# A change to a kernel

A Trainium2 kernel in raw Bass. Each change is traced through the code before it is run; then its result is given, and at the end why.

## The inputs

The reference program's inputs, by name, type and shape:

~~~text
x: float32 [1, 2048, 256]
ctx_1024: float32 [1, 1601, 256]
_lenS2: int32 [1]
L0_xattn_ln_g: float32 [256]
L0_xattn_ln_b: float32 [256]
L0_xattn_Wq: float32 [256, 1024]
L0_xattn_bq: float32 [1024]
L0_xattn_Wk: float32 [256, 1024]
L0_xattn_bk: float32 [1024]
L0_xattn_Wv: float32 [256, 1024]
L0_xattn_bv: float32 [1024]
L0_xattn_Wo: float32 [1024, 256]
L0_xattn_bo: float32 [256]
L0_ffn_gate_w: float32 [8, 256]
L0_ffn_w1: float32 [8, 512, 256]
L0_ffn_w2: float32 [8, 256, 512]
L0_ffn_w3: float32 [8, 512, 256]
~~~

## The kernel

This version passes the check below. Parts that the changes do not touch are left out, as marked.

~~~python
from contextlib import ExitStack
import concourse.bass as bass
from concourse import mybir
P = 128
F32 = mybir.dt.float32
BF16 = mybir.dt.bfloat16
I32 = mybir.dt.int32
U32 = mybir.dt.uint32
ALU = mybir.AluOpType
ACT = mybir.ActivationFunctionType
AX_X = mybir.AxisListType.X
S, D, H, HD = 2048, 256, 16, 64
L = 1601
E, FF = 8, 512
EPS = 1e-5
DT = D // P
KT = -(-L // P)
LP = KT * P
ST = S // P
PAIRS = H // 2
QC = 512
CH = S // QC
QT = QC // P
VW = 2 * HD + 1
BLOCKS = 2 * CH
LAG = 2
PRING = 4
QK_UNITS = 8
FT = FF // P
WC = 2 * DT * FF + FT * D
# ... lines 31 to 36 stand in the diff
class Plan:
    def __init__(self, kt):
        self.kt = kt
        self.gsize = [2] * (kt // 2) + [1] * (kt % 2)
        self.groups = len(self.gsize)
# ... lines 42 to 45 left out
        self.units = QK_UNITS + self.v_units
# ... lines 47 to 63 left out
    def parts_of(self, s):
        i, m = divmod(s, self.groups)
        ahead, at = (2, m - self.groups + 2) if m >= self.groups - 2 else (1, m + 2)
# ... lines 67 to 96 left out
def need(eng, sem, index, per, count, least=0):
    if isinstance(index, int):
        if per * index + count > 0:
            eng.wait_ge(sem, per * index + count)
    else:
        assert per * least + count > 0
# ... lines 103 to 108 stand in the diff
    with ExitStack() as whole:
        def sem(name):
            return whole.enter_context(nc.semaphore(name))
        def maker(stack):
            def sb(name, shape, dt=F32):
                return stack.enter_context(nc.sbuf_tensor(name, shape, dt))
# ... lines 115 to 117 left out
        sb, _ = maker(whole)
# ... lines 119 to 121 left out
        ident_b = sb("ident_b", [P, P], BF16)
        eps_col = sb("eps_col", [P, 1])
# ... lines 124 to 146 stand in the diff
        experts(nc, sem, maker, locals())
def prepare(nc, sem, maker, have):
    x, ctx_in, length, g, b = (have[k] for k in ("x", "ctx_in", "length", "g", "b"))
    rope, keypos, consts, cst = (have[k] for k in ("rope", "keypos", "consts", "cst"))
    zeros = have["zeros"]
    wo, bo, w_pairs, b_pairs, bv_cols, wo32, bob = (have[k] for k in (
        "wo", "bo", "w_pairs", "b_pairs", "bv_cols", "wo32", "bob"))
    w32, w_hi, w_lo, bqk, w_loaded, w_hi_made, w_lo_made = (have[k] for k in (
        "w32", "w_hi", "w_lo", "bqk", "w_loaded", "w_hi_made", "w_lo_made"))
    XH, XL, CHI, CLO, ropeq, ropek, invalid, validc, ident_b, eps_col, ident = (have[k] for k in (
        "XH", "XL", "CHI", "CLO", "ropeq", "ropek", "invalid", "validc", "ident_b", "eps_col", "ident"))
    NT = KT + ST
    with ExitStack() as ctx:
        sb, pb = maker(ctx)
# ... lines 161 to 169 left out
        GN = 4
        groups = [(r, t, min(t + GN, z)) for r, (a, z) in enumerate(rounds) for t in range(a, z, GN)]
        NG = len(groups)
        C_GROUPS = sum(r == 0 for r, _, _ in groups)
        stats = sb("stats", [P, NG, GN, 6])
        mv = sb("mv", [P, NG, GN, 2])
        std = sb("std", [P, NG, GN])
        rstd = sb("rstd", [P, NG, GN])
# ... lines 178 to 191 left out
        wo_loaded, bias_ready = sem("wo_loaded"), sem("bias_ready")
# ... lines 193 to 211 left out
        with nc.Block() as block:
# ... lines 213 to 357 left out
            def _(pe):
# ... lines 359 to 370 left out
                J = H * HD // P
# ... lines 372 to 374 left out
                ins.then_inc(bias_ready, 1)
def attend(nc, sem, maker, have):
    XH, XL, CHI, CLO, ropeq, ropek, invalid, validc, ident_b = (have[k] for k in (
        "XH", "XL", "CHI", "CLO", "ropeq", "ropek", "invalid", "validc", "ident_b"))
    w_pairs, b_pairs, o_dram = (have[k] for k in ("w_pairs", "b_pairs", "o_dram"))
    w32, w_hi, w_lo, bqk, w_loaded, w_hi_made, w_lo_made = (have[k] for k in (
        "w32", "w_hi", "w_lo", "bqk", "w_loaded", "w_hi_made", "w_lo_made"))
# ... lines 382 to 387 stand in the diff
        Q2 = [sb(f"Q2_{a}", [HD + 1, S], BF16) for a in range(2)]
# ... lines 389 to 396 stand in the diff
        by_cos = sb("by_cos", [P, 2, QC])
# ... lines 398 to 412 left out
        pj_ready = sem("pj_ready")
        pj_read_act = sem("pj_read_act")
        swapped = [sem(f"swapped{i}") for i in range(4)]
        cos_done, sin_done, sum_made, turn_done = sem("cos_done"), sem("sin_done"), sem("sum_made"), sem("turn_done")
        key0_made = sem("key0_made")
        qk_hi_made, qk_lo_made = sem("qk_hi_made"), sem("qk_lo_made")
        v_hi_made, v_lo_made = sem("v_hi_made"), sem("v_lo_made")
        q_loaded = [sem("q_loaded0"), sem("q_loaded1")]
        k_loaded = [sem("k_loaded0"), sem("k_loaded1")]
# ... lines 422 to 441 left out
        with nc.Block() as block:
            @block.tensor
            def _(pe):
                def program(pl):
                    def project(pair, u, least=0):
# ... lines 447 to 454 left out
                        if u < QK_UNITS:
                            kind, cols, n = pl.unit_block(u)
                            hi, lo = ((XH, XL), (CHI, CLO))[kind]
                            steps = [(w, z, d) for d in range(DT) for w, z in ((w_hi, hi), (w_hi, lo), (w_lo, hi))]
# ... lines 459 to 741 left out
            def _(pool):
                def program(pl):
# ... lines 744 to 779 left out
                    def slot(p, s, last):
# ... lines 781 to 802 left out
                    pool.tensor_copy(wo_hi[:], wo32[:]).then_inc(wo_hi_made, 1)
                    pool.wait_ge(wo_hi_made, 1)
                    pool.tensor_tensor(wo_lo[:], wo32[:], wo_hi[:], ALU.subtract)
                    for s in range(LAG):
                        slot(0, s, False)
                    body(pair, pool)
                for_key_count(pool, length, program)
# ... lines 810 to 815 stand in the diff
                        for h in range(2):
# ... lines 817 to 819 left out
                    def load_q(pair, a):
                        need(sp, qk_lo_made, pair, QK_UNITS, 4, 0 if isinstance(pair, int) else 1)
                        r = slice(a * HD, (a + 1) * HD)
                        sp.dma_start(Q1[a][0:HD, :], next_hi[0][r, :]).then_inc(q_loaded[a], 16)
                        sp.dma_start(Q1[a][HD:P, :], next_hi[0][r, :]).then_inc(q_loaded[a], 16)
                        sp.dma_start(Q2[a][0:HD, :], next_lo[0][r, :]).then_inc(q_loaded[a], 16)
                    def load_k(pair, a):
# ... lines 827 to 829 left out
                        sp.dma_start(K1[a][0:HD, 0:n], next_hi[1][r, 0:n]).then_inc(k_loaded[a], 16)
                        sp.dma_start(K1[a][HD:P, 0:n], next_lo[1][r, 0:n]).then_inc(k_loaded[a], 16)
                        sp.dma_start(K2[a][0:HD, 0:n], next_hi[1][r, 0:n]).then_inc(k_loaded[a], 16)
# ... lines 833 to 835 left out
                    def clear(p, k):
                        n = p * PAIR_CLEARS + k
                        if k < PAIR_CLEARS and n < CLEARS:
                            sp.dma_start(x_slots[n * P:(n + 1) * P, :], zeros[:]).then_inc(zeroed, 16)
                    def store(p, i):
                        a, c = set_of(i)
                        need(sp, o_made, p, BLOCKS, i + 1 + 2)
                        rows = o_dram[c * QC:(c + 1) * QC, :].rearrange("(t p) d -> p t d", p=P)
                        sp.dma_start(rows[:, :, bass.ds(p * P + a * HD, HD)], o_out[:, i % 2, :, :]).then_inc(o_stored[i % 2], 16)
                    def pair(p, last):
# ... lines 846 to 851 stand in the diff
                                if s == pl.hook_slot(u):
# ... lines 853 to 877 left out
                    for i in range(2):
                        sp.wait_ge(o_stored[i], 16 + 16 * PAIRS * BLOCKS // 2)
                for_key_count(sp, length, program)
def experts(nc, sem, maker, have):
    x, gate, w_exp, o_dram, out, wo_hi, wo_lo, bob = (have[k] for k in (
# ... lines 883 to 894 stand in the diff
        top = sb("top", [P, 4, QT])
        ew = sb("ew", [P, 4, QT])
        chosen = sb("chosen", [P, ST, E], BF16)
        before_b = sb("before_b", [P, P], BF16)
        ones_b = sb("ones_b", [P, P], BF16)
# ... lines 900 to 906 left out
        slot = sb("slot", [P, 2, ST], U32)
        first_low = sb("first_low", [P, 2, QT])
        ew_part = sb("ew_part", [P, 4, QT])
        high_weight = sb("high_weight", [P, ST])
# ... lines 911 to 916 left out
        row_f = sb("row_f", [1, 3, MT])
# ... lines 918 to 924 stand in the diff
def project_out(nc, sem, maker, have):
    x, gate, o_dram, ident, eps_col, x1, yrows, logits, cst, out, x1_stored = (have[k] for k in (
        "x", "gate", "o_dram", "ident", "eps_col", "x1", "yrows", "logits", "cst", "out", "x1_stored"))
    rank8, x_slots, zeroed = (have[k] for k in ("rank8", "x_slots", "zeroed"))
    g8, pick, top, ew, chosen, before_b, ones_b, region, count, filled, tiles, tri = (have[k] for k in (
        "g8", "pick", "top", "ew", "chosen", "before_b", "ones_b", "region", "count", "filled", "tiles", "tri"))
    slot_of, slot_f, slot, first_low, ew_part, high_weight, ended, skipped, owner_f, owner = (have[k] for k in (
        "slot_of", "slot_f", "slot", "first_low", "ew_part", "high_weight", "ended", "skipped", "owner_f", "owner"))
    scatter_f, scatters, row_f, tile_row = (have[k] for k in ("scatter_f", "scatters", "row_f", "tile_row"))
    high_weighted, high_weights_set, scattered_low, scattered_high, owner_made = (have[k] for k in (
        "high_weighted", "high_weights_set", "scattered_low", "scattered_high", "owner_made"))
    at = P + KT + E
    rows_before = cst[:, at:at + P]
    experts_before = cst[:, at + P:at + P + E * E]
    multiples = cst[:, at + P + E * E:at + P + E * E + ST]
# ... lines 940 to 952 stand in the diff
        stats = sb("stats2", [P, 2, 6])
# ... lines 954 to 994 stand in the diff
                                 x1[:, c * QT:(c + 1) * QT, :]).then_inc(x1_stored, 16)
            @block.scalar
            def _(act):
                def load_x(c):
                    act.dma_start(x1[:, c * QT:(c + 1) * QT, :],
# ... lines 1000 to 1012 stand in the diff
                        act.wait_ge(ot_ready, t + 1)
                        if t >= 2:
                            act.wait_ge(wp_ready, t - 1)
                        act.activation(OH[:, t % 2, :, :], ot[t % 2][:].rearrange("p b k c -> p (b k) c"), ACT.Copy).then_inc(oh_made, 1)
                    t = step - 2
                    if 0 <= t < ST:
                        act.wait_ge(mv_made, t + 1)
                        act.activation(std[:, t % 2:t % 2 + 1], mv[:, t % 2, 1:2], ACT.Sqrt, bias=eps_col[:]).then_inc(sd_made, 1)
                    t = step - 4
                    if 0 <= t < ST:
                        act.wait_ge(yt_ready, t + 1)
# ... lines 1024 to 1042 stand in the diff
                def scatter_low(c):
                    if c == 0:
# ... lines 1045 to 1076 stand in the diff
                def then(ins):
                    chain[0] += 1
                    ins.then_inc(picked, 1)
                    dve.wait_ge(picked, chain[0])
                def choose(c):
                    ranks = rank8.unsqueeze(1).to_broadcast([P, QT, E])
                    left = logits[:, batch(c), :]
                    dve.wait_ge(gp_read, QT * (c + 1))
# ... lines 1085 to 1096 left out
                    dve.tensor_tensor(chosen[:, batch(c), :], pick[0][:], pick[1][:], ALU.add).then_inc(chosen_made, 1)
                    dve.tensor_tensor(top[:, 2, :], top[:, 1, :], top[:, 0, :], ALU.subtract).then_inc(routed, 1)
                def place(c):
                    dve.wait_ge(pc_ready, c + 1)
                    dve.tensor_tensor(slot_of[:], pc[:, c * QT * E:(c + 1) * QT * E].rearrange("p (t e) -> p t e", e=E),
                                      region[:].unsqueeze(1).to_broadcast([P, QT, E]), ALU.add).then_inc(pc_read, 1)
                    dve.wait_ge(pc_read, c + 1)
                    for k in range(2):
                        then(dve.tensor_tensor(g8[k][:], slot_of[:], pick[k][:], ALU.mult))
                        then(dve.tensor_reduce(slot_f[:, k, :], g8[k][:], AX_X, ALU.add))
                    then(dve.tensor_tensor(slot_f[:, 2, :], slot_f[:, 0, :], slot_f[:, 1, :], ALU.min))
                    then(dve.tensor_tensor(slot_f[:, 3, :], slot_f[:, 0, :], slot_f[:, 1, :], ALU.max))
                    dve.tensor_copy(slot[:, :, batch(c)], slot_f[:, 2:4, :]).then_inc(slots_made, 1)
                def weights(c):
                    dve.wait_ge(exp_made, c + 1)
                    then(dve.tensor_scalar(ew[:, 1, :], ew[:, 0, :], 1.0, None, ALU.add))
                    then(dve.reciprocal(ew[:, 2, :], ew[:, 1, :]))
                    then(dve.tensor_tensor(ew[:, 3, :], ew[:, 0, :], ew[:, 2, :], ALU.mult))
                    then(dve.tensor_tensor(first_low[:, 0, :], slot_f[:, 0, :], slot_f[:, 1, :], ALU.is_lt))
                    then(dve.tensor_tensor(first_low[:, 1, :], slot_f[:, 0, :], slot_f[:, 1, :], ALU.is_gt))
                    for k, (into, done) in enumerate(((row_weights[:, batch(c)], low_weighted), (high_weight[:, batch(c)], high_weighted))):
                        for m in range(2):
                            then(dve.tensor_tensor(ew_part[:, 2 * k + m, :], ew[:, 2 + m, :], first_low[:, (k + m) % 2, :], ALU.mult))
                        dve.tensor_tensor(into, ew_part[:, 2 * k, :], ew_part[:, 2 * k + 1, :], ALU.add).then_inc(done, 1)
                    dve.wait_ge(high_weighted, c + 1)
                def owners():
# ... lines 1123 to 1142 left out
                    then(dve.tensor_scalar(row_f[:, 2, :], row_f[:, 1, :], float(E * S), None, ALU.min))
                    then(dve.tensor_copy(tile_row[:], row_f[:, 2, :]))
                    then(dve.tensor_scalar(scatter_f[:, 0, :], tile_numbers[0:1, :], tiles[0:1, 2, 0:1], None, ALU.is_ge))
                    then(dve.tensor_scalar(scatter_f[:, 1, :], scatter_f[:, 0, :], 1.0, None, ALU.add))
# ... lines 1147 to 1162 stand in the diff
                        dve.bn_stats(stats[:, t % 2, :], x1[:, t, :]).then_inc(st_made, 1)
                        dve.wait_ge(st_made, t + 1)
                        dve.bn_aggr(mv[:, t % 2, :], stats[:, t % 2, :]).then_inc(mv_made, 1)
                    t = step
                    if t < ST:
                        dve.wait_ge(oh_made, t + 1)
                        dve.tensor_tensor(OL[:, t % 2, :, :], ot[t % 2][:].rearrange("p b k c -> p (b k) c"), OH[:, t % 2, :, :],
                                          ALU.subtract).then_inc(ol_made, 1)
                    t = step - 3
                    if 0 <= t < ST:
# ... lines 1173 to 1187 stand in the diff
                        dve.tensor_copy(logits[:, t, :], gp[:, 0:E]).then_inc(gp_read, 1)
                    if step >= 2 * QT and step % QT == 0:
                        choose(step // QT - 2)
# ... lines 1191 to 1200 stand in the diff
                        pe.matmul(mine, ones_b[:], chosen[:, t:t + 1, :].to_broadcast([P, QT, E]), start=False, stop=False)
                    for t in range(c * QT, (c + 1) * QT - 1):
                        ins = pe.matmul(mine[:, (t + 1 - c * QT) * E:QT * E], ones_b[:],
                                        chosen[:, t:t + 1, :].to_broadcast([P, (c + 1) * QT - 1 - t, E]),
                                        start=False, stop=t == (c + 1) * QT - 2)
                    ins.then_inc(pc_ready, 1)
# ... lines 1207 to 1217 stand in the diff
                        pe.wait_ge(ol_made, t + 1)
# ... lines 1219 to 1236 stand in the diff
                        pe.wait_ge(yf_made, t + 1)
                        if t == 0:
# ... lines 1239 to 1245 stand in the diff
                        ins.then_inc(gp_ready, 1)
                places(CH - 1)
                pe.wait_ge(x1_made, ST - 1)
                for t in range(ST):
# ... lines 1250 to 1256 stand in the diff
        "high_weighted", "high_weights_set", "scattered_low", "scattered_high", "owner_made"))
    W3, W2 = DT * FF, 2 * DT * FF
    TURN = 6
# ... lines 1260 to 1265 stand in the diff
        hid_lo = sb("hid_lo", [P, 2, FF], BF16)
        hT = sb("hT", [P, 2, 2, FT, P], BF16)
        y_out = sb("y_out", [P, TURN, D])
        p1 = pb("p1", [P, FF])
        p3 = pb("p3", [P, FF])
        pxt = pb("pxt", [P, 2, DT, P], BF16)
        pht = [pb(f"pht{i}", [P, 2, FT, P], BF16) for i in range(2)]
        py = [pb(f"py{i}", [P, 512]) for i in range(2)]
# ... lines 1274 to 1280 stand in the diff
        hid_lo_made = sem("hid_lo_made")
# ... lines 1282 to 1286 left out
        row_weights = yrows[:, :, D + 1]
        def body(program, engine):
            program(0, range(1, MT), True)
        with nc.Block() as block:
            @block.sync
            def _(sp):
                def load(i, q=0):
# ... lines 1294 to 1298 left out
                    sp.wait_ge(rows_placed, sp.value_load(scatters[0:1, bass.ds(q * TURN + i, 1)], min_val=1, max_val=2))
                    sp.dma_start(x_in[:, i % TURN, :], x_slots[bass.ds(row, P), :]).then_inc(x_tile[i % TURN], 16)
                def turn(q, tiles_, last):
                    for j in tiles_:
                        if not last or j + TURN < tiles_.stop:
# ... lines 1304 to 1310 stand in the diff
            @block.scalar
            def _(act):
# ... lines 1313 to 1316 left out
                def results(i, q=0):
                    need(act, ht_ready, q, TURN, i + 1)
                    need(act, down_ready, q, TURN, i + 1)
                    act.activation(hT[:, i % 2, 0, :, :], pht[0][:, 0, :, :], ACT.Copy).then_inc(ht_hi_made, 1)
                    need(act, down_ready, q, TURN, i + 1 + 2)
                    need(act, y_stored[i % TURN], q, 16, 16 * (i // TURN))
                    act.activation(y_out[:, i % TURN, :], py[i % 2][:, 0:D], ACT.Identity,
                                   scale=x_in[:, i % TURN, D + 1:D + 2]).then_inc(y_made, 1)
# ... lines 1325 to 1334 left out
            def _(pool):
                def store(i):
                    pool.wait_ge(x_tile[i % TURN], 16 * (i // TURN + 1))
                    pool.wait_ge(y_made, i + 1 + 2)
                    if i >= 1:
                        pool.wait_ge(y_stored[(i - 1) % TURN], 16 * ((i - 1) // TURN + 1))
# ... lines 1341 to 1354 stand in the diff
                for i in range(MT):
                    store(i)
# ... lines 1357 to 1362 stand in the diff
                def hidden(i, q=0):
                    need(dve, silu_made, q, TURN, i + 1)
                    need(dve, up3_ready, q, TURN, i + 1)
                    dve.tensor_tensor(hid[:, i % 2, :], act_s[:, i % 2, :], p3[:], ALU.mult).then_inc(hid_made, 1)
                def low(i, q=0):
                    need(dve, hid_made, q, TURN, i + 1 + 1)
                    dve.tensor_tensor(hid_lo[:, i % 2, :], hid[:, i % 2, :], hi_half(hid[:, i % 2, :])[:, 1::2],
                                      ALU.subtract).then_inc(hid_lo_made, 1)
# ... lines 1371 to 1374 left out
                def turn(q, tiles_, last):
                    for j in tiles_:
                        turn_low(j - 1, q)
                        hidden(j, q)
# ... lines 1379 to 1400 stand in the diff
                    if which == 0:
# ... lines 1402 to 1404 left out
                    steps = [(h, w, d) for d in range(DT) for h, w in ((0, we_hi), (0, we_lo), (1, we_hi))]
                    for n, (h, w, d) in enumerate(steps):
                        at = which * W3 + d * FF
# ... lines 1408 to 1420 left out
                def down(expert, i, q=0):
# ... lines 1422 to 1424 left out
                    for f in range(FT):
                        for n, (h, w) in enumerate(((0, we_hi), (0, we_lo), (1, we_hi))):
                            at = W2 + f * D
# ... lines 1428 to 1431 left out
                def turn(q, tiles_, last):
# ... lines 1433 to 1435 left out
                    for j in tiles_:
# ... lines 1437 to 1442 left out
                        if j + 1 < tiles_.stop:
                            before, mine = mine, owner_of(j + 1)
                pe.sem_inc(down_ready, 2)
# ... lines 1446 to 1451 stand in the diff
                body(turn, pe)
# ... lines 1453 to 1497 left out
~~~

## The check

Each version is built for the chip and then run in the instruction-level simulator with its race detector on. The run must end, and the outputs must be finite and agree with the reference within bounds. A version can fail by a data race, a semaphore race, a deadlock, NaN or inf, wrong values, a read of memory that it has not written, or a refusal by the build. The simulator fills memory that was never written with NaN and refuses most reads of bytes that still belong to an earlier tile.

## Change 1, to the kernel above

~~~diff
--- before.py
+++ after.py
@@ -31,6 +31,8 @@
 MT = (2 * S + E * (P - 1)) // P
 KEY_TILES = (10, 11, 12, 13)
 RW = D + 2
+HALF = WC // 2
+POOL_HALVES, EARLY_HALVES = 12, 14
 SLOT_ROWS = E * S + P
 CLEARS = SLOT_ROWS // P
 PAIR_CLEARS = -(-CLEARS // (PAIRS - 1))
@@ -103,6 +105,24 @@
         eng.wait_ge(sem, index * per + count)
 def hi_half(ap):
     return ap.bitcast(BF16)
+def expert_space(we):
+    words, views, at = we[:].rearrange("p e c -> p (e c)"), {}, 0
+    for name, d, n, dt in (("XH", DT, S, BF16), ("XL", DT, S, BF16), ("CHI", DT, LP, BF16), ("CLO", DT, LP, BF16),
+                           ("ropeq", 2, S, F32), ("ropek", 2, LP, F32), ("invalid", 1, LP, BF16),
+                           ("next_q_hi", 1, S, BF16), ("next_k_hi", 1, LP, BF16),
+                           ("next_q_lo", 1, S, BF16), ("next_k_lo", 1, LP, BF16),
+                           ("w32", 3 * DT, P, F32), ("w_hi", 3 * DT, P, BF16), ("w_lo", 3 * DT, P, BF16),
+                           ("wo32", H * HD // P, D, F32)):
+        size = d * n if dt == F32 else d * n // 2
+        ap = words[:, at:at + size]
+        if dt == BF16:
+            ap = ap.bitcast(BF16)
+        views[name] = ap.rearrange("p (d n) -> p d n", d=d) if d > 1 else ap
+        at += size
+    assert at <= E * WC
+    return views
+def half(w, n):
+    return w[:, n // 2, (n % 2) * HALF:(n % 2 + 1) * HALF]
 def build(nc, x, ctx_in, length, g, b, w_pairs, b_pairs, bv_cols, wo, bo, gate, w_exp, rope, keypos, consts, out):
     o_dram = nc.dram_tensor("attention_out", [S, H * HD], F32, kind="Internal").ap()
     x_slots = nc.dram_tensor("expert_inputs", [SLOT_ROWS, RW], F32, kind="Internal").ap()
@@ -124,23 +144,20 @@
         wo_hi = sb("wo_hi", [P, H * HD // P, D], BF16)
         wo_lo = sb("wo_lo", [P, H * HD // P, D], BF16)
         bob = sb("bob", [P, D])
+        we = sb("we", [P, E, WC])
+        we_pairs = we[:].rearrange("p e c -> p (e c)").bitcast(BF16).rearrange("p (e c h) -> p e c h", e=E, h=2)
+        we_lo, we_hi = we_pairs[:, :, :, 0], we_pairs[:, :, :, 1]
+        we_loaded = [sem(f"we_loaded{e}") for e in range(E)]
+        early = expert_space(we)
         ident = cst[:, 0:P]
         rank8 = cst[:, P + KT:P + KT + 8]
         with ExitStack() as upto_attend:
             sb, _ = maker(upto_attend)
-            XH = sb("XH", [P, DT, S], BF16)
-            XL = sb("XL", [P, DT, S], BF16)
-            CHI = sb("CHI", [P, DT, LP], BF16)
-            CLO = sb("CLO", [P, DT, LP], BF16)
-            ropeq = sb("ropeq", [P, 2, S])
-            ropek = sb("ropek", [P, 2, LP])
-            invalid = sb("invalid", [P, LP], BF16)
+            XH, XL, CHI, CLO, ropeq, ropek, invalid = (early[k] for k in ("XH", "XL", "CHI", "CLO", "ropeq", "ropek", "invalid"))
             validc = sb("validc", [P, KT])
-            w32 = sb("w32", [P, 3, DT, P])
-            w_hi = sb("w_hi", [P, 3, DT, P], BF16)
-            w_lo = sb("w_lo", [P, 3, DT, P], BF16)
+            w32, w_hi, w_lo = (early[k].rearrange("p (k d) n -> p k d n", d=DT) for k in ("w32", "w_hi", "w_lo"))
             bqk = sb("bqk", [P, 2])
-            wo32 = sb("wo32", [P, H * HD // P, D])
+            wo32 = early["wo32"]
             w_loaded, w_hi_made, w_lo_made = sem("w_loaded"), sem("w_hi_made"), sem("w_lo_made")
             prepare(nc, sem, maker, locals())
             attend(nc, sem, maker, locals())
@@ -382,6 +399,7 @@
     length = have["length"].unsqueeze(0)
     wo32, wo_hi, wo_lo = (have[k] for k in ("wo32", "wo_hi", "wo_lo"))
     x_slots, zeros, zeroed = (have[k] for k in ("x_slots", "zeros", "zeroed"))
+    w_exp, we, we_loaded, early = (have[k] for k in ("w_exp", "we", "we_loaded", "early"))
     with ExitStack() as ctx:
         sb, pb = maker(ctx)
         Q1 = [sb(f"Q1_{a}", [P, S], BF16) for a in range(2)]
@@ -389,8 +407,8 @@
         K1 = [sb(f"K1_{a}", [P, LP], BF16) for a in range(2)]
         K2 = [sb(f"K2_{a}", [HD + 1, LP], BF16) for a in range(2)]
         VV = [sb(f"VV_{a}", [P, KT, VW], BF16) for a in range(2)]
-        next_hi = [sb("next_q_hi", [P, S], BF16), sb("next_k_hi", [P, LP], BF16)]
-        next_lo = [sb("next_q_lo", [P, S], BF16), sb("next_k_lo", [P, LP], BF16)]
+        next_hi = [early["next_q_hi"], early["next_k_hi"]]
+        next_lo = [early["next_q_lo"], early["next_k_lo"]]
         next_v = sb("next_v", [P, 2, KT, VW], BF16)
         q32 = sb("q32", [P, 4, QC])
         q32s = sb("q32s", [P, 4, QC])
@@ -810,6 +828,15 @@
             @block.sync
             def _(sp):
                 def program(pl):
+                    def load_expert(e):
+                        if e == 0:
+                            sp.wait_ge(pj_ready, PAIRS * pl.units)
+                            sp.wait_ge(turn_done, PAIRS * QK_UNITS)
+                            sp.wait_ge(qk_lo_made, PAIRS * QK_UNITS)
+                            for a in range(2):
+                                sp.wait_ge(q_loaded[a], 48 * PAIRS)
+                                sp.wait_ge(k_loaded[a], 48 * PAIRS)
+                        sp.dma_start(we[:, e, :], w_exp[e]).then_inc(we_loaded[e], 16)
                     def swap(pair, u, least=0):
                         kind, cols, n = pl.unit_block(u)
                         need(sp, pj_read_act, pair, QK_UNITS, u + 1, least)
@@ -846,6 +873,10 @@
                         for s in range(LAG, BLOCKS * pl.groups + LAG):
                             if s % pl.groups == 1 and s > pl.groups:
                                 store(p, s // pl.groups - 1)
+                            if last and s % pl.groups == 2 and 1 <= s // pl.groups < BLOCKS:
+                                load_expert(s // pl.groups - 1)
+                                if s // pl.groups == BLOCKS - 1:
+                                    load_expert(E - 1)
                             if last:
                                 continue
                             for u in range(QK_UNITS):
@@ -883,12 +914,11 @@
         "x", "gate", "w_exp", "o_dram", "out", "wo_hi", "wo_lo", "bob"))
     ident, ident_b, eps_col, rank8, cst, x_slots, zeroed = (have[k] for k in (
         "ident", "ident_b", "eps_col", "rank8", "cst", "x_slots", "zeroed"))
+    we, we_hi, we_lo, we_loaded = (have[k] for k in ("we", "we_hi", "we_lo", "we_loaded"))
     with ExitStack() as both:
         sb, _ = maker(both)
         x1 = sb("x1", [P, ST, D])
         yrows = sb("yrows", [P, ST, RW])
-        we_hi = sb("we_hi", [P, E, WC], BF16)
-        we_lo = sb("we_lo", [P, E, WC], BF16)
         logits = sb("logits", [P, ST, E])
         g8 = [sb(f"g8_{i}", [P, QT, E]) for i in range(3)]
         pick = [sb(f"pick{i}", [P, QT, E]) for i in range(2)]
@@ -918,7 +948,7 @@
         tile_row = sb("tile_row", [1, MT], I32)
         x1_stored = sem("x1_stored")
         high_weighted, high_weights_set = sem("high_weighted"), sem("high_weights_set")
-        scattered_low, scattered_high = sem("scattered_low"), sem("scattered_high")
+        scattered_low, scattered_high = [sem(f"scattered_low{c}") for c in range(CH)], sem("scattered_high")
         owner_made = sem("owner_made")
         project_out(nc, sem, maker, locals())
         mixture(nc, sem, maker, locals())
@@ -940,13 +970,13 @@
     tile_numbers = cst[:, at + P + E * E + ST:at + P + E * E + ST + MT]
     first_row, partition = multiples, cst[:, P:P + 1]
     row_weights = yrows[:, :, D + 1]
-    w_exp, we_hi, we_lo = (have[k] for k in ("w_exp", "we_hi", "we_lo"))
-    HALF = WC // 2
+    we, we_hi, we_lo, we_loaded = (have[k] for k in ("we", "we_hi", "we_lo", "we_loaded"))
     wo_hi, wo_lo, bob = (have[k] for k in ("wo_hi", "wo_lo", "bob"))
     J = H * HD // P
     with ExitStack() as ctx:
         sb, pb = maker(ctx)
-        o_in = sb("o_in", [P, 2, J * P])
+        OB = 4
+        o_in = sb("o_in", [P, OB, J * P])
         OH = sb("OH", [P, 2, J, P], BF16)
         OL = sb("OL", [P, 2, J, P], BF16)
         gate_sb = sb("gate_sb", [P, DT, E])
@@ -954,41 +984,34 @@
         mv = sb("mv2", [P, 2, 2])
         std = sb("std2", [P, 2])
         rstd = sb("rstd2", [P, 2])
-        normed = sb("normed2", [P, 2, D])
-        WS = 3
-        we32 = sb("we32", [P, WS, HALF])
+        bias_rows = sb("bias_rows", [P, D], BF16)
         YF = sb("YF", [P, 2, DT, P])
         ot = [pb(f"ot{i}", [P, 2, 4, P]) for i in range(2)]
         wp = [pb(f"wp{i}", [P, 512]) for i in range(2)]
         yt = pb("yt", [P, 4, P])
         gp = pb("gp", [P, 512])
-        o_loaded = [sem("o_loaded0"), sem("o_loaded1")]
+        o_loaded = [sem(f"o_loaded{i}") for i in range(OB)]
         x_in_loaded = [sem(f"x_in_loaded{c}") for c in range(CH)]
         gate_loaded = sem("gate_loaded")
-        bias_added = sem("bias_added")
+        bias_high, bias_ready = sem("bias_high"), sem("out_bias_ready")
         ot_ready, oh_made, ol_made = sem("ot_ready"), sem("oh_made"), sem("ol_made")
         wp_ready, x1_made, st_made, mv_made, sd_made, rs_made, nm_made = (sem(n) for n in (
             "wp_ready", "x1_made", "st_made", "mv_made", "sd_made", "rs_made", "nm_made"))
-        yt_ready, yf_made, y_hi_made, y_lo_made, gp_ready, gp_read = (sem(n) for n in (
-            "yt_ready", "yf_made", "y_hi_made", "y_lo_made", "gp_ready", "gp_read"))
-        we_loaded = [sem(f"we_loaded{i}") for i in range(WS)]
-        we_hi_made, we_lo_made = sem("we_hi_made"), sem("we_lo_made")
+        yt_ready, yf_made, gp_ready, gp_read = (sem(n) for n in ("yt_ready", "yf_made", "gp_ready", "gp_read"))
         routed, picked, exp_made, chosen_made, pc_ready, pc_read, counted, slots_made, low_weighted = (sem(n) for n in (
             "routed", "picked", "exp_made", "chosen_made", "pc_ready", "pc_read", "counted", "slots_made", "low_weighted"))
         pc = gp[:, E:E + ST * E]
         counts = wp[0][:, 0:E]
         def batch(c):
             return slice(c * QT, (c + 1) * QT)
-        def half(w, n):
-            return w[:, n // 2, (n % 2) * HALF:(n % 2 + 1) * HALF]
         STEPS = ST + 5
         with nc.Block() as block:
             @block.sync
             def _(sp):
                 for t in range(ST):
-                    if t >= 2:
-                        sp.wait_ge(ot_ready, t - 1)
-                    sp.dma_start(o_in[:, t % 2, :], o_dram[t * P:(t + 1) * P, :]).then_inc(o_loaded[t % 2], 16)
+                    if t >= OB:
+                        sp.wait_ge(ot_ready, t - OB + 1)
+                    sp.dma_start(o_in[:, t % OB, :], o_dram[t * P:(t + 1) * P, :]).then_inc(o_loaded[t % OB], 16)
                 for c in range(CH):
                     sp.wait_ge(x1_made, QT * (c + 1))
                     sp.dma_start(out[0, c * QC:(c + 1) * QC, :].rearrange("(t p) d -> p t d", p=P),
@@ -1000,13 +1023,9 @@
                                   x[0, c * QC:(c + 1) * QC, :].rearrange("(t p) d -> p t d", p=P)).then_inc(x_in_loaded[c], 16)
                 load_x(0)
                 act.dma_start(gate_sb[:], gate).then_inc(gate_loaded, 16)
-                def load_half(n):
-                    act.dma_start(we32[:, n % WS, :], w_exp[n // 2, :, (n % 2) * HALF:(n % 2 + 1) * HALF]).then_inc(we_loaded[n % WS], 16)
                 def exponential(c):
                     act.wait_ge(routed, c + 1)
                     act.activation(ew[:, 0, :], top[:, 2, :], ACT.Exp).then_inc(exp_made, 1)
-                load_half(0)
-                load_half(1)
                 for step in range(STEPS):
                     t = step
                     if t < ST:
@@ -1024,19 +1043,10 @@
                         if t >= 2:
                             act.wait_ge(gp_ready, t - 1)
                         act.activation(YF[:, t % 2, :, :], yt[:, 0:DT, :], ACT.Copy).then_inc(yf_made, 1)
-                        act.activation(yrows[:, t, 0:D].bitcast(BF16)[:, 0:D], normed[:, t % 2, :], ACT.Copy).then_inc(y_hi_made, 1)
-                    n = step
-                    if n < 2 * E:
-                        act.wait_ge(we_loaded[n % WS], 16 * (n // WS + 1))
-                        act.activation(half(we_hi, n), we32[:, n % WS, :], ACT.Copy).then_inc(we_hi_made, 1)
-                        if n + 2 < 2 * E:
-                            if n + 2 >= WS:
-                                act.wait_ge(we_lo_made, n + 3 - WS)
-                            load_half(n + 2)
                     if step % QT == 0 and step // QT + 1 < CH:
                         load_x(step // QT + 1)
-                    if step >= 2 * QT + 1 and (step - 1) % QT == 0:
-                        exponential((step - 1) // QT - 2)
+                    if step >= 2 * QT + 2 and (step - 2) % QT == 0:
+                        exponential((step - 2) // QT - 2)
                 exponential(CH - 1)
             @block.gpsimd
             def _(pool):
@@ -1045,32 +1055,27 @@
                         pool.wait_ge(zeroed, 16 * CLEARS)
                     pool.wait_ge(slots_made, c + 1)
                     pool.wait_ge(low_weighted, c + 1)
-                    pool.wait_ge(y_lo_made, QT * (c + 1))
                     for t in range(c * QT, (c + 1) * QT):
                         pool.indirect_dma_start(x_slots, bass.IndirectOffsetOnAxis(slot[:, 0, t:t + 1], 0),
-                                                yrows[:, t, :], None).then_inc(scattered_low, 16)
+                                                yrows[:, t, :], None).then_inc(scattered_low[c], 16)
                 def scatter_high(c):
-                    pool.wait_ge(scattered_low, 16 * QT * (c + 1))
+                    pool.wait_ge(scattered_low[c], 16 * QT)
                     pool.wait_ge(high_weighted, c + 1)
                     pool.tensor_copy(row_weights[:, batch(c)], high_weight[:, batch(c)]).then_inc(high_weights_set, 1)
                     pool.wait_ge(high_weights_set, c + 1)
                     for t in range(c * QT, (c + 1) * QT):
                         pool.indirect_dma_start(x_slots, bass.IndirectOffsetOnAxis(slot[:, 1, t:t + 1], 0),
                                                 yrows[:, t, :], None).then_inc(scattered_high, 16)
-                for step in range(STEPS):
-                    n = step
-                    if n < 2 * E:
-                        pool.wait_ge(we_hi_made, n + 1)
-                        pool.tensor_tensor(half(we_lo, n), we32[:, n % WS, :], half(we_hi, n), ALU.subtract).then_inc(we_lo_made, 1)
-                    t = step - 4
-                    if 0 <= t < ST:
-                        pool.wait_ge(y_hi_made, t + 1)
-                        pool.tensor_tensor(yrows[:, t, 0:D].bitcast(BF16)[:, D:2 * D], normed[:, t % 2, :], yrows[:, t, 0:D].bitcast(BF16)[:, 0:D], ALU.subtract).then_inc(y_lo_made, 1)
-                    if step >= 2 * QT + 2 and step % QT == 2:
-                        scatter_low(step // QT - 2)
-                    if step >= 3 * QT and step % QT == 0:
-                        scatter_high(step // QT - 3)
-                scatter_low(CH - 1)
+                for n in range(POOL_HALVES):
+                    if n % 2 == 0:
+                        pool.wait_ge(we_loaded[n // 2], 16)
+                    pool.tensor_tensor(half(we_lo, n), half(we, n), half(we_hi, n), ALU.subtract)
+                scatter_low(0)
+                scatter_low(1)
+                scatter_high(0)
+                scatter_low(2)
+                scatter_high(1)
+                scatter_low(3)
             @block.vector
             def _(dve):
                 chain = [0]
@@ -1147,16 +1152,18 @@
                     dve.tensor_copy(scatters[:], scatter_f[:, 1, :]).then_inc(owner_made, 1)
                 ids = yrows[:].bitcast(I32)
                 dve.tensor_scalar(ids[:, :, D], first_row, partition, None, ALU.add)
+                dve.memset(ones_b[:], 1.0)
+                dve.tensor_scalar(bias_rows[:], bob[:], 2.0 / P, None, ALU.mult).then_inc(bias_high, 1)
+                dve.wait_ge(bias_high, 1)
+                dve.scalar_tensor_tensor(out=bias_rows[P // 2:P, :], in0=bob[P // 2:P, :], scalar=2.0 / P, in1=bias_rows[P // 2:P, :],
+                                         op0=ALU.mult, op1=ALU.subtract).then_inc(bias_ready, 1)
                 dve.tensor_copy(before_b[:], rows_before)
-                dve.memset(ones_b[:], 1.0)
                 dve.tensor_scalar(region[:], rank8, -float(S), float(E * S), ALU.mult, ALU.add)
                 for step in range(STEPS):
                     t = step - 2
                     if 0 <= t < ST:
                         if t % QT == 0:
                             dve.wait_ge(x_in_loaded[t // QT], 16)
-                        dve.tensor_tensor(x1[:, t, :], x1[:, t, :], bob[:], ALU.add).then_inc(bias_added, 1)
-                        dve.wait_ge(bias_added, t + 1)
                         dve.wait_ge(wp_ready, t + 1)
                         dve.tensor_tensor(x1[:, t, :], wp[t % 2][:, 0:D], x1[:, t, :], ALU.add).then_inc(x1_made, 1)
                         dve.wait_ge(x1_made, t + 1)
@@ -1173,15 +1180,12 @@
                         dve.wait_ge(sd_made, t + 1)
                         dve.reciprocal(rstd[:, t % 2:t % 2 + 1], std[:, t % 2:t % 2 + 1]).then_inc(rs_made, 1)
                         dve.wait_ge(rs_made, t + 1)
-                        if t >= 2:
-                            dve.wait_ge(yt_ready, t - 1)
-                            dve.wait_ge(y_lo_made, t - 1)
-                        dve.tensor_scalar(normed[:, t % 2, :], x1[:, t, :], mv[:, t % 2, 0:1], rstd[:, t % 2:t % 2 + 1],
+                        dve.tensor_scalar(yrows[:, t, 0:D], x1[:, t, :], mv[:, t % 2, 0:1], rstd[:, t % 2:t % 2 + 1],
                                           ALU.subtract, ALU.mult).then_inc(nm_made, 1)
-                    if step >= 2 * QT + 1 and (step - 1) % QT == 0:
-                        place((step - 1) // QT - 2)
                     if step >= 2 * QT + 2 and (step - 2) % QT == 0:
-                        weights((step - 2) // QT - 2)
+                        place((step - 2) // QT - 2)
+                    if step >= 2 * QT + 3 and (step - 3) % QT == 0:
+                        weights((step - 3) // QT - 2)
                     t = step - 5
                     if 0 <= t < ST:
                         dve.wait_ge(gp_ready, t + 1)
@@ -1191,10 +1195,14 @@
                 place(CH - 1)
                 weights(CH - 1)
                 owners()
+                for n in range(POOL_HALVES, EARLY_HALVES):
+                    dve.wait_ge(we_loaded[n // 2], 16)
+                    dve.tensor_tensor(half(we_lo, n), half(we, n), half(we_hi, n), ALU.subtract)
             @block.tensor
             def _(pe):
                 def places(c):
                     pe.wait_ge(chosen_made, c + 1)
+                    pe.wait_ge(gp_read, min(QT * (c + 1) + 1, ST))
                     mine = pc[:, c * QT * E:(c + 1) * QT * E]
                     pe.matmul(mine, before_b[:], chosen[:, batch(c), :].rearrange("p t e -> p (t e)"), start=True, stop=False)
                     for t in range(c * QT):
@@ -1207,11 +1215,11 @@
                 for step in range(STEPS):
                     t = step
                     if t < ST:
-                        pe.wait_ge(o_loaded[t % 2], 16 * (t // 2 + 1))
+                        pe.wait_ge(o_loaded[t % OB], 16 * (t // OB + 1))
                         if t >= 2:
                             pe.wait_ge(ol_made, t - 1)
                         for j in range(J):
-                            ins = pe.transpose(ot[t % 2][:, j // 4, j % 4, :], o_in[:, t % 2, j * P:(j + 1) * P], ident)
+                            ins = pe.transpose(ot[t % 2][:, j // 4, j % 4, :], o_in[:, t % OB, j * P:(j + 1) * P], ident)
                         ins.then_inc(ot_ready, 1)
                     t = step - 1
                     if 0 <= t < ST:
@@ -1219,18 +1227,21 @@
                         if t >= 2:
                             pe.wait_ge(x1_made, t - 1)
                         steps = [(z, w, j) for j in range(J) for z, w in ((OH, wo_hi), (OH, wo_lo), (OL, wo_hi))]
+                        if t == 0:
+                            pe.wait_ge(bias_ready, 1)
+                        pe.matmul(wp[t % 2][:, 0:D], ones_b[:], bias_rows[:], start=True, stop=False)
                         for n, (z, w, j) in enumerate(steps):
-                            ins = pe.matmul(wp[t % 2][:, 0:D], z[:, t % 2, j, :], w[:, j, :], start=n == 0, stop=n == len(steps) - 1)
+                            ins = pe.matmul(wp[t % 2][:, 0:D], z[:, t % 2, j, :], w[:, j, :], start=False, stop=n == len(steps) - 1)
                         ins.then_inc(wp_ready, 1)
-                    if step >= 2 * QT + 1 and (step - 1) % QT == 0:
-                        places((step - 1) // QT - 2)
+                    if step >= 2 * QT + 2 and (step - 2) % QT == 0:
+                        places((step - 2) // QT - 2)
                     t = step - 4
                     if 0 <= t < ST:
                         pe.wait_ge(nm_made, t + 1)
                         if t >= 1:
                             pe.wait_ge(yf_made, t)
                         for d in range(DT):
-                            ins = pe.transpose(yt[:, d, :], normed[:, t % 2, d * P:(d + 1) * P], ident)
+                            ins = pe.transpose(yt[:, d, :], yrows[:, t, d * P:(d + 1) * P], ident)
                         ins.then_inc(yt_ready, 1)
                     t = step - 5
                     if 0 <= t < ST:
@@ -1239,7 +1250,7 @@
                             pe.wait_ge(gate_loaded, 16)
                         else:
                             pe.wait_ge(gp_read, t)
-                        if t >= QT and t % QT == 0:
+                        if t >= QT and t % QT == 1:
                             pe.wait_ge(pc_read, t // QT)
                         for d in range(DT):
                             ins = pe.matmul(gp[:, 0:E], YF[:, t % 2, d, :], gate_sb[:, d, :], start=d == 0, stop=d == DT - 1)
@@ -1250,7 +1261,7 @@
                     ins = pe.matmul(counts, ones_b[:], chosen[:, t, :], start=t == 0, stop=t == ST - 1)
                 ins.then_inc(counted, 1)
 def mixture(nc, sem, maker, have):
-    out, yrows, we_hi, we_lo = (have[k] for k in ("out", "yrows", "we_hi", "we_lo"))
+    out, yrows, we, we_hi, we_lo, we_loaded = (have[k] for k in ("out", "yrows", "we", "we_hi", "we_lo", "we_loaded"))
     ident_b, x_slots, x1_stored = (have[k] for k in ("ident_b", "x_slots", "x1_stored"))
     slot, high_weight, owner, scatters, tile_row = (have[k] for k in ("slot", "high_weight", "owner", "scatters", "tile_row"))
     high_weighted, high_weights_set, scattered_low, scattered_high, owner_made = (have[k] for k in (
@@ -1260,6 +1271,7 @@
     with ExitStack() as ctx:
         sb, pb = maker(ctx)
         x_in = sb("x_in", [P, TURN, RW])
+        x_lo = sb("x_lo", [P, 2, D], BF16)
         xT = sb("xT", [P, 2, 2, DT, P], BF16)
         act_s = sb("act_s", [P, 2, FF])
         hid = sb("hid", [P, 2, FF])
@@ -1274,7 +1286,8 @@
         rows_placed = sem("rows_placed")
         load_turn = sem("load_turn")
         x_tile = [sem(f"x_tile{i}") for i in range(TURN)]
-        xt_ready, xt_made = sem("xt_ready"), sem("xt_made")
+        late_lo_made = sem("late_lo_made")
+        x_lo_made, xt_ready, xt_made = sem("x_lo_made"), sem("xt_ready"), sem("xt_made")
         up1_ready, up3_ready = sem("up1_ready"), sem("up3_ready")
         silu_made = sem("silu_made")
         hid_made = sem("hid_made")
@@ -1304,7 +1317,8 @@
                             load(j + TURN, q)
                 sp.sem_inc(rows_placed, 1)
                 sp.wait_ge(owner_made, 1)
-                sp.wait_ge(scattered_low, 16 * ST)
+                for c in range(CH):
+                    sp.wait_ge(scattered_low[c], 16 * QT)
                 for i in range(TURN + 1):
                     load(i)
                 body(turn, sp)
@@ -1341,14 +1355,15 @@
                     ids = x_in[:, i % TURN, :].bitcast(I32)[:, D:D + 1]
                     pool.indirect_dma_start(out[0], bass.IndirectOffsetOnAxis(ids, 0), y_out[:, i % TURN, :], None,
                                             bounds_check=S - 1, oob_is_err=False, compute_op=ALU.add).then_inc(y_stored[i % TURN], 16)
-                last = slice((CH - 1) * QT, ST)
-                pool.wait_ge(scattered_low, 16 * ST)
-                pool.wait_ge(high_weighted, CH)
-                pool.tensor_copy(row_weights[:, last], high_weight[:, last]).then_inc(high_weights_set, 1)
-                pool.wait_ge(high_weights_set, CH)
-                for t in range((CH - 1) * QT, ST):
-                    pool.indirect_dma_start(x_slots, bass.IndirectOffsetOnAxis(slot[:, 1, t:t + 1], 0),
-                                            yrows[:, t, :], None).then_inc(scattered_high, 16)
+                for c in range(CH - 2, CH):
+                    pool.wait_ge(scattered_low[c], 16 * QT)
+                    pool.wait_ge(high_weighted, c + 1)
+                    some = slice(c * QT, (c + 1) * QT)
+                    pool.tensor_copy(row_weights[:, some], high_weight[:, some]).then_inc(high_weights_set, 1)
+                    pool.wait_ge(high_weights_set, c + 1)
+                    for t in range(c * QT, (c + 1) * QT):
+                        pool.indirect_dma_start(x_slots, bass.IndirectOffsetOnAxis(slot[:, 1, t:t + 1], 0),
+                                                yrows[:, t, :], None).then_inc(scattered_high, 16)
                 pool.wait_ge(scattered_high, 16 * ST)
                 pool.sem_inc(rows_placed, 1)
                 pool.wait_ge(x1_stored, 16 * CH)
@@ -1357,6 +1372,12 @@
                 pool.wait_ge(y_stored[(MT - 1) % TURN], 16 * ((MT - 1) // TURN + 1))
             @block.vector
             def _(dve):
+                def split_x(i):
+                    dve.wait_ge(x_tile[i % TURN], 16 * (i // TURN + 1))
+                    if i >= 2:
+                        dve.wait_ge(xt_ready, i - 1)
+                    dve.tensor_tensor(x_lo[:, i % 2, :], x_in[:, i % TURN, 0:D], hi_half(x_in[:, i % TURN, 0:D])[:, 1::2],
+                                      ALU.subtract).then_inc(x_lo_made, 1)
                 def turn_x(i, q=0):
                     need(dve, xt_ready, q, TURN, i + 1)
                     dve.tensor_copy(xT[:, i % 2, :, :, :], pxt[:]).then_inc(xt_made, 1)
@@ -1379,22 +1400,31 @@
                         if not last or j + 1 < tiles_.stop:
                             turn_x(j + 1, q)
                         low(j, q)
+                        if j + 2 < tiles_.stop:
+                            split_x(j + 2)
                 dve.sem_inc(hid_made, 1)
                 dve.sem_inc(ht_lo_made, 1)
+                for n in range(EARLY_HALVES, 2 * E):
+                    dve.wait_ge(we_loaded[n // 2], 16)
+                    dve.tensor_tensor(half(we_lo, n), half(we, n), half(we_hi, n), ALU.subtract).then_inc(late_lo_made, 1)
+                split_x(0)
+                split_x(1)
                 turn_x(0)
                 hidden(0)
                 turn_x(1)
                 low(0)
+                split_x(2)
                 body(turn, dve)
                 turn_low(MT - 1)
             @block.tensor
             def _(pe):
                 def turn_x(i, q=0):
-                    need(pe, x_tile[i % TURN], q, 16, 16 * (i // TURN + 1))
+                    need(pe, x_lo_made, q, TURN, i + 1)
                     need(pe, xt_made, q, TURN, i)
-                    for h in range(2):
-                        for d in range(DT):
-                            ins = pe.transpose(pxt[:, h, d, :], x_in[:, i % TURN, :].bitcast(BF16)[:, (h * DT + d) * P:(h * DT + d + 1) * P], ident_b[:])
+                    for d in range(DT):
+                        pe.transpose(pxt[:, 0, d, :], hi_half(x_in[:, i % TURN, 0:D])[:, 2 * d * P + 1:2 * (d + 1) * P:2], ident_b[:])
+                    for d in range(DT):
+                        ins = pe.transpose(pxt[:, 1, d, :], x_lo[:, i % 2, d * P:(d + 1) * P], ident_b[:])
                     ins.then_inc(xt_ready, 1)
                 def up(expert, which, i, q=0):
                     need(pe, xt_made, q, TURN, i + 1)
@@ -1446,6 +1476,7 @@
                 pe.wait_ge(owner_made, 1)
                 first = pe.value_load(owner[0:1, 0:1], min_val=0, max_val=E - 1)
                 turn_x(0)
+                pe.wait_ge(late_lo_made, 2 * E - EARLY_HALVES)
                 up(first, 0, 0)
                 up(first, 1, 0)
                 turn_x(1)
~~~

### Trace

1. The diff, hunk by hunk.
 - Constants HALF, POOL_HALVES=12, EARLY_HALVES=14; `expert_space` and `half`.
 - `build`: `we` [P,E,WC], interleaved bf16 views we_lo/we_hi, we_loaded[8]; the early buffers become views of `we`.
 - `attend`: next_hi/next_lo become views; SP gains `load_expert`, called in the last pair.
 - `experts`: we_hi/we_lo removed; scattered_low becomes one semaphore per batch.
 - `project_out`: o_in gets 4 slots; normed, we32, y_hi/y_lo and bias_added go; bias enters by matmul into wp; yrows holds fp32 rows; place, weights, exponential and places move later; Pool makes 12 low halves, DVE two.
 - `mixture`: x_lo, split_x, late_lo_made; batches 2 and 3 scatter high here.

2. Does the overlay fit? WC = 2·2·512 + 4·256 = 3072, so `we` holds 24576 words. Running offsets: XH 0, XL 2048, CHI 4096, CLO 5760, ropeq 7424, ropek 11520, invalid 14848, next_q_hi 15680, next_k_hi 16704, next_q_lo 17536, next_k_lo 18560, w32 19392, w_hi 20160, w_lo 20544, wo32 20928, end 22976. The assert holds and no two views overlap. `w32` has d=6 and splits into k=3, d=2, the old shape.

3. Are all experts loaded once? In the last pair s//groups runs 1..7 at s%groups==2, giving experts 0..6; at 7 `load_expert(E - 1)` gives 7. The smallest key count has 5 groups, so remainder 2 exists, and `s` reaches 7·groups+2.

4. Do the loads overwrite anything still read? SP waits once, before expert 0. `pj_ready, PAIRS * pl.units` covers PE reads of XH, XL, CHI, CLO, w_hi, w_lo; w32 is read to make w_hi and w_lo, which precede those matmuls. `turn_done` and `qk_lo_made` cover the rotation and the writes of next_*; q_loaded and k_loaded at 48·8 cover the three printed DMAs per pair and set that read next_*. Full counts are demanded, as the Trainium skill requires of DMA semaphores.
 wo32 (experts 6 and 7) is read by Pool's unsignalled `wo_lo` subtract, issued before Pool's first slot. Later Pool work follows it on every core, so any Pool count from the slots closes this; which engine raises qk_lo_made is in left-out lines. The readers of `invalid` and the exact per-unit increments of turn_done are left out too. The printed lines show no conflict.

5. Can SP stall for ever there? Its waits concern work of earlier pairs: the last pair skips the projection hooks (`if last: continue`). SP's stores before this point are already issued, and the waited counts do not need the later ones. No printed cycle.

6. Low halves: `half(we_lo, n)` is written from `half(we, n)` and `half(we_hi, n)`. The output is the low half of each input word, element i over element i, so each word is read for its own element before its low half changes. The two inputs start at the same partition. we_hi is the truncated upper half, so the remainder has at most relative 2^-7 and rounds to bf16 near 2^-16; the dropped lo·lo term is below 2^-14. `low` for hid already uses this form, so values should stay close.
 Pool does n=0..11 after we_loaded[0..5]; DVE does 12,13 after we_loaded[6] and 14,15 after we_loaded[7]. PE waits `late_lo_made` for 16−14=2 before the first `up`; the others end with the previous Block, the same boundary that hands wo_lo from attend to project_out.

7. Bias: ones_b and bias_rows give 64·hi + 64·(b/64 − hi) = b, since 2/P = 1/64. bias_rows is bf16, both inputs of `scalar_tensor_tensor` start at partition 64, and `dve.wait_ge(bias_high, 1)` separates the in-place pair. PE waits bias_ready once, on DVE work issued after the ones_b memset. `start=True` is on the bias matmul only and the rest accumulate: one group per wp bank.

8. x1 no longer has a bias add. `x_in_loaded[t // QT]` is still waited at t%4==0 and serves the batch. wp_ready precedes the read, and PE's `x1_made, t - 1` protects wp[t%2].

9. Could removed normed waits leave yrows unordered? Each t writes its own yrows row, so no slot wait is needed. PE transposes after `nm_made, t + 1`. Scatter of batch c needs low_weighted c+1; weights(c) runs at DVE step 4c+11, after gp_read for batch c, itself behind PE's nm_made wait. Ordered.

10. The gp bank holds both logits and pc. places(c) runs at PE step 4c+10. The last gp matmul before it is t=4c+4 (step 4c+9), and the new wait is gp_read ≥ 4c+5: exactly all reads. c=3 gives min(17,16)=16. Afterwards t=4c+5, at the same step, has t%4==1 and waits pc_read c+1. So neither read meets a PE write.
 Cycle? c=0: PE step 10 waits gp_read 5 from DVE step 9, needing gp_ready 5 from PE step 9. Then PE waits pc_read 1 from DVE step 10's place(0), needing oh_made 11 (ACT step 10, from PE's earlier ot_ready 11), sd_made 8 and pc_ready 1, all issued. ACT's exponential(0) at step 10 follows DVE's choose(0) at step 8. Middle c=1: steps 14 and 12, the same distances. Last: choose(3) at step 20; places, place, weights and exponential follow the loops. No cycle.

11. Does choose(c+1) overwrite inputs of weights(c)? Steps 4c+12 against 4c+11; weights waits exp_made, so top is free as well.

12. o_in: t=4 waits ot_ready 1, meaning tile 0 was transposed; t=15 waits 12, covering tile 11. o_loaded[t%4] reaches 16·(t//4+1). Exact.

13. Scatters: Pool issues low 0, low 1, high 0, low 2, high 1, low 3; each high waits its own scattered_low[c] of 64 before rewriting row weights. Mixture does high 2 and 3 with high_weights_set 3 and 4. scattered_high totals 16·16 = 256, and SP waits all four lows. Per-batch semaphores keep another batch from meeting the wait.

14. split_x: calls 0, 1, 2, then j+2 for j=1..MT-3, all tiles once. Slot i%2 is reused after `xt_ready, i - 1`, when tile i−2 is transposed. PE's `x_lo_made` i+1 implies x_tile arrived. The hi slice 2dP+1 to 2(d+1)P step 2 has 128 bf16 elements, into a bf16 pxt. SP's reuse wait on x_in is left out, but a stored tile i comes long after its split.
 Blocking: split_x(j+2) needs a load whose slot held tile j−4; turn_low(j−4) was already issued in DVE turn j−3. rows_placed comes from Pool without DVE. DVE's late halves precede split_x(0) but wait only on finished-by-itself DMA. No cycle.

15. Space: mixture gains 1 KiB; project_out drops we32 and normed (20 KiB) and gains about 8.5 KiB. Attend gains 1600 words, 6.25 KiB; prepare gains the next_* areas too. Totals cannot be formed because many allocations are left out.

16. Weighing: nothing printed fails. The riskiest new access is SP's write of expert weights over live attention buffers, closed by the five kinds of waits under `if e == 0` as far as printed; residual risk lies in unseen `invalid` readers, turn_done counts and SBUF totals. The forecast is a pass.

Verdict before the run: it passes the check (chance of passing: 80 in 100).

### Result

The version passed the check.

## Why change 1 passed

A near version failed with a data race:

~~~text
PsumBankConflict: PSUM bank conflict (core 0): PE WRITE(gp) and the earlier DVE READ(gp) both use PSUM bank 7, partitions 0-31, and nothing orders them: the earlier instruction is DVE instruction #1461 and engine PE is only synchronized with DVE instructions through #1458.
Prior Instruction I-87993 : DVE TensorCopy wait:S[gp_ready]>=5 out=[dt.float32@logits_set+32:[[128, 128], [1, 8]]] in=[dt.float32@gp_set:[[512, 128], [1, 8]]]  update:S[gp_read]++1
[cut]
~~~

From that version to this one:

~~~diff
--- before.py
+++ after.py
@@ -949,5 +949,5 @@
         x1_stored = sem("x1_stored")
         high_weighted, high_weights_set = sem("high_weighted"), sem("high_weights_set")
-        scattered_low, scattered_high = sem("scattered_low"), sem("scattered_high")
+        scattered_low, scattered_high = [sem(f"scattered_low{c}") for c in range(CH)], sem("scattered_high")
         owner_made = sem("owner_made")
         project_out(nc, sem, maker, locals())
@@ -1058,7 +1058,7 @@
                     for t in range(c * QT, (c + 1) * QT):
                         pool.indirect_dma_start(x_slots, bass.IndirectOffsetOnAxis(slot[:, 0, t:t + 1], 0),
-                                                yrows[:, t, :], None).then_inc(scattered_low, 16)
+                                                yrows[:, t, :], None).then_inc(scattered_low[c], 16)
                 def scatter_high(c):
-                    pool.wait_ge(scattered_low, 16 * QT * (c + 1))
+                    pool.wait_ge(scattered_low[c], 16 * QT)
                     pool.wait_ge(high_weighted, c + 1)
                     pool.tensor_copy(row_weights[:, batch(c)], high_weight[:, batch(c)]).then_inc(high_weights_set, 1)
@@ -1203,4 +1203,5 @@
                 def places(c):
                     pe.wait_ge(chosen_made, c + 1)
+                    pe.wait_ge(gp_read, min(QT * (c + 1) + 1, ST))
                     mine = pc[:, c * QT * E:(c + 1) * QT * E]
                     pe.matmul(mine, before_b[:], chosen[:, batch(c), :].rearrange("p t e -> p (t e)"), start=True, stop=False)
@@ -1317,5 +1318,6 @@
                 sp.sem_inc(rows_placed, 1)
                 sp.wait_ge(owner_made, 1)
-                sp.wait_ge(scattered_low, 16 * ST)
+                for c in range(CH):
+                    sp.wait_ge(scattered_low[c], 16 * QT)
                 for i in range(TURN + 1):
                     load(i)
@@ -1355,5 +1357,5 @@
                                             bounds_check=S - 1, oob_is_err=False, compute_op=ALU.add).then_inc(y_stored[i % TURN], 16)
                 for c in range(CH - 2, CH):
-                    pool.wait_ge(scattered_low, 16 * QT * (c + 1))
+                    pool.wait_ge(scattered_low[c], 16 * QT)
                     pool.wait_ge(high_weighted, c + 1)
                     some = slice(c * QT, (c + 1) * QT)
~~~

The riskiest place is the `gp` bank. It holds the logits in `gp[:, 0:E]` and the counts in `pc = gp[:, E:E + ST * E]`. Distinct columns do not help: the Trainium skill's PSUM page states that a TensorE write and a VectorE read of one bank and quadrant collide even at disjoint columns, and the message applies that rule to bank 7.

The change moves `places(c)` from PE step 4c+9 to 4c+10. In the old kernel the last logits matmul before it was t=4c+3. `chosen_made` covered that read, because `choose(c)` first waits `dve.wait_ge(gp_read, QT * (c + 1))`. Now t=4c+4 has been issued as well, and `chosen_made` does not cover its read.

The near version lacks `pe.wait_ge(gp_read, min(QT * (c + 1) + 1, ST))`. Its message names DVE #1461, a TensorCopy waiting `S[gp_ready]>=5` and writing logits at offset +32; 32/8 gives t=4. PE was synchronized only through #1458. The PE write is not identified by instruction, but is likely the first matmul of `places(0)`. The added wait asks for gp_read 5, which that very copy raises. Next, t=4c+5 waits `pc_read`, so the counts are read before PE writes that bank again.

The trace in hindsight. The forecast was right. Step 10 decided it: it set gp_read ≥ 4c+5 against the last matmul t=4c+4, and found the `t % QT == 1` wait on pc_read after it. The near version's message confirms this at c=0. The overlay offsets, step distances, o_in counts and scatter totals recount as written. Step 4 on `invalid` readers and turn_done counts, step 14 on SP's reuse wait and step 15 on SBUF totals rested on left-out lines; the pass settles them for the build and the simulator, not for a chip. The near version's missing gp_read wait does not stand in this version.

To carry over. When a software pipeline delays a matmul that shares a PSUM bank with another result, recount which matmul into that bank is now the last before it, and check that a wait covers the read of that result, even at disjoint columns.
